# A change to a kernel

A Trainium2 kernel in raw Bass. Each change is traced through the code before it is run; then its result is given, and at the end why.

## The inputs

From the reference program:

~~~python
kernel_name = 'mk_adaln_ffn_d1_seqx_r4_4a0a41'
~~~

The reference program's inputs, by name, type and shape:

~~~text
x: float32 [2, 1024, 256]
cond_1024: float32 [2, 256]
L0_cond_Wx: float32 [256, 256]
L0_cond_Wh: float32 [256, 256]
L0_cond_b: float32 [256]
L0_ffn_gate_w: float32 [8, 256]
L0_ffn_wg: float32 [8, 1024, 256]
L0_ffn_wu: float32 [8, 1024, 256]
L0_ffn_wd: float32 [8, 256, 1024]
~~~

## The kernel

This version passes the check below. Parts that the changes do not touch are left out, as marked.

~~~python
from contextlib import ExitStack
import concourse.bass as bass
from concourse import mybir
F32 = mybir.dt.float32
F16 = mybir.dt.float16
I32 = mybir.dt.int32
ALU = mybir.AluOpType
ACT = mybir.ActivationFunctionType
AX = mybir.AxisListType
P = 128
SCALE = 16.0
NEG = -3.0e38
PAD = 8
TURN_ROWS_AT = (3, 4)
TANH_AT, RANK_AT, X_HI_AT = 12, 14, 22
TICKS = 19
FIRST = 32
START, PERIOD, HALF_T = 208 + FIRST, 24, 12
R = 64
WIDE, WIDE_FIRST = 30, 6
FRONT_AT = range(FIRST + 25, FIRST + 121, 12)
UNITS, FIRST_UNITS, FIRST_STEPS = 14, 24, 6
SILU_AT, HI_AT = (2, 8), (5, 11)
MUL_AT, LO_AT = (4, 10), (6, 0)
YT_AT, WEIGH_AT, X_OUT_AT = 12, (15, 18), (21, 22)
Y_TURN_AT, X_TURN_AT = (13, 14), (19, 20)
SLICE_AT, TAKE_AT, SHIFT_AT, PASS_AT = (7, 8, 9, 11), 19, (13, 14), 15
ADD_AT, SCATTER_AT = (16, 22), (0, 3, 6, 9)
EXTRA = 2
LAST_SCATTERS = (-10, -6, -4, -1)
def build(nc, xT, x, h0T, wx, wh, bias, gateT, w_all, tok0, out):
    B, T, D = x.shape
    H = wh.shape[0]
    E = gateT.shape[2]
    KC = H // P
    TOK = B * T
    STEPS = P // B
    N = T + FIRST
    NBLK = -(-N // STEPS)
    WCOL = w_all.shape[2]
    INNER = WCOL // (3 * KC)
    IC = INNER // P
    HC = IC // 2
    GU = KC * 2 * INNER
    QW = HC * R
    CHUNK = 512
    NCH = E * WCOL // CHUNK
    RING = 4
    REGION = TOK + P
    ROWP = H + PAD
    RT = 22
    NPAIR = (N - START) // PERIOD
    DYN = NPAIR + EXTRA
    J = E // 2
    W = 2 * TOK // R + J
    WL = W + 1
    BIG = 1.0e6
    SEEDS = -(-STEPS // 3) * 2 * B
    assert KC == 2 and B == 2 and HC * R * 2 == 512 and (N - START) % PERIOD == 0 and START - FIRST > 2 * NCH
    assert 2 * HC * KC * 3 == 2 * HALF_T * 2 and PERIOD == 2 * HALF_T and STEPS * B == P
    assert FIRST * B == R and N - (NBLK - 1) * STEPS == FIRST
    rows_dram = nc.dram_tensor("expert_rows", (E * REGION, ROWP), F32, kind="Internal").ap()
    rows_by_expert = rows_dram.rearrange("(e s) c -> s e c", e=E)
    w_cols = w_all.rearrange("p e c -> p (e c)")
    def pair_of(n):
        return divmod(n - START, PERIOD)
    def busy_act(n):
        p, o = pair_of(n)
        if p < -1 or (p == -1 and o not in X_OUT_AT):
            return False
        return o % HALF_T in SILU_AT + HI_AT or o in X_OUT_AT + WEIGH_AT + (YT_AT,)
    def rows_at(blk):
        return [tt for tt in range(5, STEPS) if not busy_act(blk * STEPS + tt)][:4]
    def late(blk):
        return max(1, rows_at(blk)[3] + 1 - RANK_AT)
    def first(blk):
        return 0 if blk else FIRST
    def x_hi_at(blk):
        if blk == 0:
            return FIRST + 3
        return [tt for tt in range(X_HI_AT, STEPS) if not busy_act(blk * STEPS + tt)][0]
    def scatter_steps(blk):
        n = blk * STEPS + TICKS + 1 + late(blk)
        if blk == NBLK - 1:
            return [max(n, N + k) for k in LAST_SCATTERS]
        return [m for m in range(n, n + 2 * PERIOD) if (m - START) % PERIOD in SCATTER_AT][:4]
    def count_step(blk):
        return scatter_steps(blk)[0] - 1 if blk == NBLK - 1 else scatter_steps(blk)[3] - 3
    def scattered(groups):
        return 64 * groups - 32 * (groups > 0) - 32 * (groups == NBLK)
    def pieces(blk):
        return (2, 3) if blk == 1 else (0, 1) if blk == NBLK else (0, 1, 2, 3)
    def slice_step(p):
        return START + (p - 1) * PERIOD + SLICE_AT[0]
    def counted(p):
        n = slice_step(p)
        return sum(count_step(blk) < n for blk in range(1, NBLK))
    with ExitStack() as ctx:
        def sb(name, shape, dt):
            return ctx.enter_context(nc.sbuf_tensor(name, shape, dt))
        def ps(name, shape, dt):
            return ctx.enter_context(nc.psum_tensor(name, shape, dt))
        def sem(name):
            return ctx.enter_context(nc.semaphore(name))
        w_hi = sb("w_hi", [P, E, WCOL], F16)
        w_lo = sb("w_lo", [P, E, WCOL], F16)
        w_hi_cols = w_hi[:].rearrange("p e c -> p (e c)")
        w_lo_cols = w_lo[:].rearrange("p e c -> p (e c)")
        ident32 = sb("ident32", [P, P], F32)
        ident16 = sb("ident16", [P, P], F16)
        tri = sb("tri", [P, P], F16)
        all1 = sb("all1", [P, P], F16)
        wh_hi = sb("wh_hi", [P, 2, H], F16)
        wh_lo = sb("wh_lo", [P, 2, H], F16)
        wh_hi_cols = wh_hi[:].rearrange("p k n -> p (k n)")
        early = sb("early", [P, 4 * H + P], F32)
        wx_hi = early[:, 0:H].bitcast(F16).rearrange("p (k n) -> p k n", k=2)
        wx_lo = early[:, H:2 * H].bitcast(F16).rearrange("p (k n) -> p k n", k=2)
        xt = early[:, 2 * H:3 * H].rearrange("p (k n) -> p k n", k=2)
        x_hi = early[:, 3 * H:3 * H + P].bitcast(F16).rearrange("p (k n) -> p k n", k=2)
        x_lo = early[:, 3 * H + P:4 * H].bitcast(F16).rearrange("p (k n) -> p k n", k=2)
        b_sb = sb("b_sb", [P, 2], F32)
        seed_cols = early[:, 4 * H:4 * H + SEEDS]
        seed = seed_cols.rearrange("p (t c b) -> p t c b", c=2, b=B)
        h0 = sb("h0", [P, 2, B], F32)
        hi = sb("hi", [P, 2, 2, P], F16)
        lo = sb("lo", [P, 2, 2, P], F16)
        h32 = sb("h32", [P, 8], F32)
        gate_hi = sb("gate_hi", [P, 2, E], F16)
        gate_lo = sb("gate_lo", [P, 2, E], F16)
        rev = sb("rev", [P, E], F32)
        base = sb("base", [P, E], F32)
        seen = sb("seen", [P, 2, E], F16)
        lg = sb("lg", [P, E], F32)
        lg2 = sb("lg2", [P, E], F32)
        pick = sb("pick", [P, E], F32)
        oh1 = sb("oh1", [P, E], F32)
        oh2 = sb("oh2", [P, E], F32)
        chosen = sb("chosen", [P, E], F16)
        here = sb("here", [P, 2], F32)
        rank = sb("rank", [P, E], F32)
        st = sb("st", [P, 8], F32)
        slot = sb("slot", [R, 2, 2], I32)
        tok = sb("tok", [P, 1], F32)
        rows = sb("rows", [P, 2, ROWP], F32)
        rows16 = rows[:, :, 0:H].bitcast(F16)
        meta = rows[:, :, H:H + 2]
        pad = sb("pad", [P, ROWP], F32)
        trash = sb("trash", [P, 1], F32)
# ... lines 150 to 192 left out
        bank = [ps(f"bank{n}", [P, 512], F32) for n in range(8)]
        xw = bank[0:3]
# ... lines 195 to 215 left out
        s_zh = sem("hi_products_done")
        s_clr = sem("xw_seeded")
# ... lines 218 to 220 left out
        s_pre = sem("preact")
        s_hi = sem("h_hi")
        s_h32 = sem("h_full")
        s_lo = sem("h_lo")
# ... lines 225 to 247 left out
        s_sil = sem("silu_done")
        s_hid = sem("hidden_done")
        s_hhi = sem("hT_hi_done")
        s_hlo = sem("hT_lo_done")
        s_d = sem("down_done")
        s_yt = sem("yT_copied")
        s_yb = sem("y_turned")
        s_y = sem("y_weighed")
        s_scat = sem("y_added")
        s_scat_last = sem("y_added_last")
        block = ctx.enter_context(nc.Block())
        def preact(n):
            blk, t = divmod(n, STEPS)
            c = blk % 2 * P + t // 3 * 2 * B
            return xw[n % 3][:, c:c + 2 * B]
        def fixed(v):
            return isinstance(v, int)
        def wide(p):
            return fixed(p) and p < WIDE
        def expert(p, half):
            return (p + WIDE_FIRST) % E if wide(p) else 2 * (p % (E // 2)) + half
        def parts(p):
            return p if wide(p) else 2 * p - WIDE
        LISTED, ENDS = 13, 10
        def end_of(eng, j):
            return eng.value_load(ends[0:1, j:j + 1], min_val=1 + j, max_val=W) + DYN
        def end_of_all(eng):
            eng.wait_ge(s_ls, ENDS)
            return end_of(eng, J - 1)
        def split_of(blk, tt):
            n = blk * STEPS + tt - 4 - FIRST
            return n if 0 <= n < 2 * NCH else None
        def half_stage(n):
            return stage[:, n // 2 % RING, (n % 2) * CHUNK // 2:(n % 2 + 1) * CHUNK // 2]
        @block.sync
        def _(sp):
# ... lines 284 to 289 left out
            def load_x(blk):
                sp.wait_ge(s_xlo, blk)
                sp.dma_start(xt, xT[:, :, blk * P:(blk + 1) * P]).then_inc(s_x, 16)
            def load_chunk(c):
                if c >= RING:
                    sp.wait_ge(s_cl, 2 * (c - RING + 1))
                sp.dma_start(stage[:, c % RING], w_cols[:, c * CHUNK:(c + 1) * CHUNK]).then_inc(s_st[c % RING], 16)
            def load_pair(p, groups):
                sp.wait_ge(s_sc, scattered(groups))
                sp.wait_ge(s_row, p + 1 if fixed(p) else set_count)
                if not fixed(p) or p > 0:
                    sp.wait_ge(s_xtp, 2 * p if fixed(p) else turned_count)
                    sp.wait_ge(s_tk, 3 * p if fixed(p) else taken_count)
                for half in range(2):
                    row = sp.value_load(row_now[0:1, half:half + 1], min_val=0, max_val=E * REGION - R)
                    sp.dma_start(xrow[half * R:(half + 1) * R, :], rows_dram[bass.ds(row, R), :]).then_inc(s_xrow, 16)
            sp.wait_ge(s_prep, 5)
            for c in range(RING):
# ... lines 308 to 311 left out
            for n in range(FIRST, N):
# ... lines 313 to 320 left out
                if n == START + 1:
                    sp.dma_start(out[0:TOK, :], x.rearrange("b t d -> (b t) d")).then_inc(s_acc, 16)
                    sp.dma_start(out[TOK:TOK + P, :], pad[:, 0:H]).then_inc(s_acc, 16)
                if tt == max(X_HI_AT, first(blk)) + 8 and blk + 2 < NBLK:
                    load_x(blk + 2)
                if o == SLICE_AT[1] and p >= -1:
# ... lines 327 to 329 left out
            for p in range(NPAIR + 1, DYN):
                load_pair(p, NBLK - 1)
            load_pair(DYN, NBLK)
            end = end_of_all(sp)
            set_count = sp.alloc_register("set_count")
# ... lines 335 to 339 left out
            with sp.Fori(DYN + 1, end + 1) as p:
                load_pair(p, NBLK)
                sp.reg_add(set_count, set_count, 1)
                sp.reg_add(turned_count, turned_count, 2)
# ... lines 344 to 346 left out
        def _(pe):
            def xw_mm(blk, r, n):
                m, k = n // 6, n // 3 % 2
                w, xpart = ((wx_hi, x_hi), (wx_hi, x_lo), (wx_lo, x_hi))[n % 3]
                t0 = (r - blk * STEPS) % 3
                steps = len(range(t0, STEPS, 3))
                c = blk % 2 * P
                dst = xw[r][:, c:c + P].rearrange("p (t c b) -> p t c b", c=2, b=B)[:, 0:steps, m, :]
                mv = xpart[:, k, :].rearrange("p (t b) -> p t b", b=B)[:, t0:STEPS:3, :]
                return pe.matmul(dst, w[:, k, m * P:(m + 1) * P], mv, start=False, stop=False, skip_group_check=True)
            def next_xw(blk, tt):
                each = 1 if blk else 2
                n = tt - x_hi_at(blk) - 2
                if n == 0:
                    pe.wait_ge(s_xlo, blk + 2)
                if 0 <= n < 36 // each:
                    for k in range(each):
                        mm = xw_mm(blk + 1, (blk * STEPS + tt + 2) % 3, n // 3 * each + k)
                    if n == 36 // each - 1:
                        mm.then_inc(s_xw, 1)
                    return each
                return 0
            def hi_products(n):
                blk, tt = divmod(n - 1, STEPS)
                pe.wait_ge(s_hi, n - FIRST + 1)
                for w in (wh_hi, wh_lo):
                    for m in range(2):
                        for k in range(2):
                            mm = pe.matmul(preact(n)[:, B * m:B * m + B], w[:, k, m * P:(m + 1) * P],
                                           hi[:, blk % 2, k, B * tt:B * tt + B], start=False, stop=False,
                                           skip_group_check=True)
                mm.then_inc(s_zh, 1)
            def logits(i, g):
                if g > 0:
                    pe.wait_ge(s_cnt, g)
                else:
                    pe.wait_ge(s_prep, 5)
                n = 0
                for k in range(2):
                    for hp, gp in ((hi, gate_hi), (hi, gate_lo), (lo, gate_hi)):
                        mm = pe.matmul(p_lg, hp[:, i, k, :], gp[:, k, :], start=(n == 0), stop=(n == 5))
                        n += 1
                mm.then_inc(s_lg, 1)
            def turn_rows(i, g, part):
                pe.wait_ge(s_rt, g * RT + 1)
                src = lo if part else hi
                for k in range(2):
                    c = part * H + k * P
                    mm = pe.transpose(p_rows[:, c:c + P], src[:, i, k, :], ident16[:])
                mm.then_inc(s_tr, 1)
            def ranks(i, g):
                pe.wait_ge(s_rows, g * 4 + 4)
                pe.wait_ge(s_rt, g * RT + 13)
                pe.matmul(p_rank, tri[:], chosen[:], start=True, stop=False)
                pe.matmul(p_rank, all1[:], seen[:, i, :], start=False, stop=True)
                pe.matmul(p_cnt, all1[:], seen[:, 1 - i, :], start=False, stop=True,
                          skip_group_check=True).then_inc(s_rk, 1)
            def route(i, g, tt):
                blk = g + 1
                if tt == 0:
                    logits(i, g)
                    return 6
                if tt in TURN_ROWS_AT:
                    turn_rows(i, g, TURN_ROWS_AT.index(tt))
                    return 4
                if tt == RANK_AT + late(blk):
                    ranks(i, g)
                    return 3
                return 0
            def turn_x(p, part):
                if part == 0:
                    pe.wait_ge(s_xrow, 32 * (p + 1))
                    if not fixed(p) or p > 1:
                        pe.wait_ge(s_y, parts(p - 1))
                for c in range(KC * part, KC * part + KC):
                    mm = pe.transpose(p_x[:, c * P:(c + 1) * P], xrow16[:, c * P:(c + 1) * P], ident16[:])
                mm.then_inc(s_xtp, 1)
            def turn_y(p, m):
                if m == 0:
                    pe.wait_ge(s_yt, p + 1)
                    pe.wait_ge(s_xt, 2 * p + 4)
                mm = pe.transpose(p_y[:, m * P:(m + 1) * P], yT[:, m * P:(m + 1) * P], ident32[:])
                if m == 1:
                    mm.then_inc(s_yb, 1)
            def gate_up(p, half, e, up, g, n0, n1):
                q = 2 * p + half
# ... lines 433 to 449 left out
                if n1 == each * 3 * KC:
                    mm.then_inc(s_u if up else s_g, 1)
            def down(p, half, e, g, n0, n1):
                q = 2 * p + half
# ... lines 454 to 461 left out
                for n in range(n0, n1):
# ... lines 463 to 466 left out
                    mm = pe.matmul(p_yT[:, a:a + cols], w[:, e, col:col + P],
                                   part[half][:, g * QW + c * cols:g * QW + (c + 1) * cols], start=(opens and n == 0),
                                   stop=(closes and n % 6 == 5 and c == each - 1), skip_group_check=True)
                if n1 == each * 6:
                    mm.then_inc(s_d, 1)
            def keep_warm(dst, n):
                while n > 0:
                    pe.matmul(dst[:, 0:min(n, 4) * R], wh_hi[:, 0, 0:P], wh_hi_cols[:, 0:min(n, 4) * R],
                              start=False, stop=True, skip_group_check=True)
                    n -= 4
            def heavy(n):
                return pair_of(n)[1] in Y_TURN_AT + X_TURN_AT or (n >= STEPS and n % STEPS in (0,) + TURN_ROWS_AT)
            def tile(p, o, n):
                half, w = divmod(o, HALF_T)
                part, sub = divmod(w, 2)
                fewer = HALF_T + 2 * (heavy(n ^ 1) - heavy(n))
                n0, n1 = (2 * HALF_T - fewer, 2 * HALF_T) if sub else (0, fewer)
                pq, hq = (p, 0) if half else (p - 1, 1)
                t = pq if part in (2, 5) else p
                if t < 0:
                    return 0
                if wide(t):
                    m0, m1 = n0 // 2, n1 // 2
                else:
                    m0, m1 = n0, n1
                if part in (2, 5):
                    down(pq, hq, expert(pq, hq), part // 3, m0, m1)
                else:
                    gate_up(p, half, expert(p, half), int(part in (1, 4)), part // 3, m0, m1)
                return n1 - n0
            def free_cols(o):
                part = o % HALF_T // 2
                if part in (2, 5):
                    return p_yT[:, 2 * P:4 * P]
                dst = p_u if part in (1, 4) else p_g
                return dst[:, 0:QW] if part // 3 else dst[:, QW:2 * QW]
            def step(blk, i, tt):
                n = blk * STEPS + tt
                p, o = pair_of(n)
                last = blk == NBLK - 1
                pi, pt = (i, tt - 1) if tt else (1 - i, STEPS - 1)
                if not last and tt - first(blk) in (2, 3, 4):
                    pe.wait_ge(s_clr, 3 * blk + tt - first(blk) + 2)
                if n + 1 < N:
                    hi_products(n + 1)
                else:
                    pe.wait_ge(s_hi, T + 1)
                pe.wait_ge(s_lo, n - FIRST + 1)
                for m in range(2):
                    for k in range(2):
                        mm = pe.matmul(preact(n)[:, B * m:B * m + B], wh_hi[:, k, m * P:(m + 1) * P],
                                       lo[:, pi, k, B * pt:B * pt + B], start=False, stop=False, skip_group_check=True)
                mm.then_inc(s_pre, 1)
                units = 0
                if p >= 0:
                    units += tile(p, o, n)
                if not last:
                    units += next_xw(blk, tt)
                if blk:
                    units += route(1 - i, blk - 1, tt)
                if p >= 1 and o in Y_TURN_AT:
                    turn_y(p - 1, Y_TURN_AT.index(o))
                    units += 4
                if p >= -1 and o in X_TURN_AT:
                    turn_x(p + 1, X_TURN_AT.index(o))
                    units += 4
                if p >= 0:
                    keep_warm(free_cols(o), (FIRST_UNITS if n < START + FIRST_STEPS else UNITS) - units)
            pe.wait_ge(s_c, 1)
            for r in range(3):
                mm = pe.matmul(xw[r][:, 0:2 * P].rearrange("p (a c) -> p a c", a=2), all1[:],
                               all1[:].unsqueeze(1).to_broadcast([P, 2, P]), start=True, stop=True,
                               skip_group_check=True)
            mm.then_inc(s_bits, 1)
            for n in range(15):
                pe.matmul(bank[(3, 4, 6)[n % 3]][:].rearrange("p (a c) -> p a c", a=4), all1[:],
                          all1[:].unsqueeze(1).to_broadcast([P, 4, P]), start=True, stop=True, skip_group_check=True)
            pe.wait_ge(s_whi, 1)
            pe.wait_ge(s_prep, 2)
            pe.wait_ge(s_xlo, 1)
            pe.wait_ge(s_clr, 3)
            for r in range(3):
                for n in range(12):
                    mm = xw_mm(0, r, n)
            mm.then_inc(s_xw, 1)
            pe.wait_ge(s_whi, 2)
            pe.wait_ge(s_prep, 3)
            pe.wait_ge(s_cp, 5)
            hi_products(FIRST)
            for n in range(FIRST, N):
                step(n // STEPS, n // STEPS % 2, n % STEPS)
            ALL = HC * 6
            def finish_pair(p, e):
                for g in range(2):
                    down(p, 1, e, g, 0, ALL)
            def both(p, half, e, g):
                for up in range(2):
                    gate_up(p, half, e, up, g, 0, ALL)
            def whole_pair(p, j, between=None):
                ea, eb = 2 * j, 2 * j + 1
                both(p, 0, ea, 0)
                for m in range(2):
                    turn_y(p - 1, m)
                both(p, 0, ea, 1)
                both(p, 1, eb, 0)
                if between is not None:
                    between()
                both(p, 1, eb, 1)
# ... lines 575 to 578 left out
                finish_pair(p, eb)
            g = NBLK - 1
            pe.wait_ge(s_hi, T + 1)
            pe.wait_ge(s_lo, T + 1)
            logits(g % 2, g)
            finish_pair(NPAIR - 1, expert(NPAIR - 1, 1))
# ... lines 585 to 587 left out
            ends_of = [pe.alloc_register(f"end_of_loop{j}") for j in range(J - 1)]
            to = []
            def load_ends():
                pe.wait_ge(s_ls, ENDS)
                three = pe.value_load(ends2[0:1, 1:2], min_val=1, max_val=(W << 16) + (W << 8) + W)
                last = end_of(pe, J - 1)
                for j, reg in enumerate(ends_of):
                    if j:
                        pe.reg_alu(reg, three, 8 * j, ALU.logical_shift_right)
                        pe.reg_alu(reg, reg, 255, ALU.bitwise_and)
                    else:
                        pe.reg_alu(reg, three, 255, ALU.bitwise_and)
                    to.append(pe.snap(reg, donate=True, min_val=1 + j, max_val=W) + DYN)
                to.append(last)
# ... lines 602 to 610 left out
        def _(act):
            def copy_rows(g, n):
                act.wait_ge(s_tr, g * 2 + 2)
                if n == 0 and g > 0:
                    act.wait_ge(s_sc, scattered(g))
                cols = slice((n % 2) * H, (n % 2 + 1) * H)
                act.copy(rows16[:, n // 2, cols], p_rows[:, cols]).then_inc(s_rows, 1)
            def tanh_weight(g):
                act.wait_ge(s_rt, g * RT + 10)
                act.activation(st[:, 6:7], st[:, 5:6], ACT.Tanh, scale=0.5 / SCALE).then_inc(s_tanh, 1)
            def x_out(p, part):
                act.wait_ge(s_xtp, 2 * p + 2)
                if not fixed(p):
                    act.wait_ge(s_u, 4 * p)
                elif p > 1:
                    act.wait_ge(s_u, 4 * p - 4)
                xs = x_Tb if fixed(p) and p < DYN and p % 2 else x_Ta
                act.copy(xs[:, KC * part:KC * (part + 1), :].rearrange("p c t -> p (c t)"),
                         p_x[:, KC * part * P:KC * (part + 1) * P]).then_inc(s_xt, 1)
            def silu(p, half, g):
                q = 2 * p + half
                act.wait_ge(s_g, 2 * q + g + 1)
                if not fixed(q) or q:
                    act.wait_ge(s_hlo, 2 * q + g - 1)
                act.activation(hid[:, g * QW:(g + 1) * QW], p_g[:, g * QW:(g + 1) * QW],
                               ACT.Silu, scale=1 / SCALE).then_inc(s_sil, 1)
            def hidden_hi(p, half, g):
                q = 2 * p + half
                act.wait_ge(s_hid, 2 * q + g + 1)
                if not fixed(q) or q > 1:
                    act.wait_ge(s_d, 2 * q + g - 3)
                act.copy(hT_hi[half][:, g * QW:(g + 1) * QW], hid[:, g * QW:(g + 1) * QW]).then_inc(s_hhi, 1)
            def copy_yT(p):
                act.wait_ge(s_d, 4 * p + 4)
                if not fixed(p) or p:
                    act.wait_ge(s_yb, p)
                act.copy(yT, p_yT[:, 0:2 * P]).then_inc(s_yt, 1)
            def weigh(p, half):
                if half == 0:
                    act.wait_ge(s_yb, p + 1)
                    act.wait_ge(s_yb, p + 1)
                act.wait_ge(s_mt, 2 * parts(p) + 2 * half + 2)
                part = slice(0, P) if wide(p) else slice(half * R, (half + 1) * R)
                act.activation(y_sb[part, :], p_y[part, :], ACT.Copy,
                               scale=weight_now[part, 0:1]).then_inc(s_y, 1)
            def split(n):
                c, cols = n // 2, slice(n * CHUNK // 2, (n + 1) * CHUNK // 2)
                act.wait_ge(s_st[c % RING], 16 * (c // RING + 1))
                act.activation(w_hi_cols[:, cols], half_stage(n), ACT.Copy, scale=SCALE).then_inc(s_ch, 1)
            def hi_of(n):
                blk, tt = divmod(n, STEPS)
                act.wait_ge(s_zh, n - FIRST + 1)
                src = preact(n).rearrange("p (c b) -> p c b", c=2)
                act.activation(hi[:, blk % 2, :, B * tt:B * tt + B], src, ACT.Tanh, scale=1 / SCALE).then_inc(s_hi, 1)
            def step(blk, i, tt):
                n = blk * STEPS + tt
                p, o = pair_of(n)
                if n + 1 < N:
                    hi_of(n + 1)
                act.wait_ge(s_pre, n - FIRST + 1)
                act.activation(h32[:, 4 * (tt % 2):4 * (tt % 2) + 4], preact(n), ACT.Tanh,
                               scale=1 / SCALE).then_inc(s_h32, 1)
                if p >= 0:
                    half, w = divmod(o, HALF_T)
                    if p == 0 and o == SILU_AT[0]:
                        act.wait_ge(s_cl, 2 * NCH)
                    if w in SILU_AT:
                        silu(p, half, SILU_AT.index(w))
                    if w in HI_AT:
                        hidden_hi(p, half, HI_AT.index(w))
                    if p >= 1 and o == YT_AT:
                        copy_yT(p - 1)
                    if p >= 1 and o in WEIGH_AT and (o == WEIGH_AT[0] or not wide(p - 1)):
                        weigh(p - 1, WEIGH_AT.index(o))
                if p >= -1 and o in X_OUT_AT:
                    x_out(p + 1, X_OUT_AT.index(o))
                if blk:
                    if tt in rows_at(blk):
                        copy_rows(blk - 1, rows_at(blk).index(tt))
                    if tt == TANH_AT:
                        tanh_weight(blk - 1)
                if blk < NBLK - 1 and tt == x_hi_at(blk):
                    act.wait_ge(s_x, 16 * (blk + 2))
                    act.wait_ge(s_xw, blk + 1)
                    act.copy(x_hi, xt).then_inc(s_xhi, 1)
                if split_of(blk, tt) is not None:
                    split(split_of(blk, tt))
            act.dma_start(wh_sb, wh.rearrange("(k p) n -> p k n", p=P)).then_inc(s_wh, 16)
            act.wait_ge(s_c, 1)
            act.activation(st[:, 7:8], all1[:, 0:1], ACT.Silu)
            act.wait_ge(s_wx, 32)
            act.activation(wx_hi, wx_sb, ACT.Copy, scale=SCALE).then_inc(s_whi, 1)
            act.wait_ge(s_x, 16)
            act.copy(x_hi, xt).then_inc(s_xhi, 1)
            act.wait_ge(s_wh, 16)
            act.activation(wh_hi[:], wh_sb, ACT.Copy, scale=SCALE).then_inc(s_whi, 1)
            act.wait_ge(s_h0, 16)
            act.copy(hi[:, 0, :, R - B:R], h0[:]).then_inc(s_hi, 1)
            hi_of(FIRST)
            for n in range(FIRST, N):
                step(n // STEPS, n // STEPS % 2, n % STEPS)
            def nothing(n):
                pass
            def whole_pair(p, between=nothing):
                silu(p, 0, 0)
                between(0)
                hidden_hi(p, 0, 0)
                silu(p, 0, 1)
                between(1)
                weigh(p - 1, 0)
                hidden_hi(p, 0, 1)
                silu(p, 1, 0)
                weigh(p - 1, 1)
                between(2)
# ... lines 725 to 729 left out
                copy_yT(p)
            g = NBLK - 1
            def rows_and_weight(n):
                if n < 2:
                    copy_rows(g, 2 * n)
                    copy_rows(g, 2 * n + 1)
                else:
                    tanh_weight(g)
# ... lines 738 to 747 left out
        def _(v):
            def present(g):
                return here[:, 0:1] if g == 0 else here[:, 1:2] if g == NBLK - 1 else None
            def route(i, g, tick):
                def done(k):
                    v.wait_ge(s_rt, g * RT + k)
                def op(o):
                    o.then_inc(s_rt, 1)
# ... lines 756 to 825 left out
            def count(g):
                v.wait_ge(s_rk, g + 1)
                v.tensor_tensor(have[:], p_cnt, base[:], ALU.add).then_inc(s_cnt, 1)
            def make_slice(p, k, es=None):
                if es is None:
                    es = slice(expert(p, 0), expert(p, 1) + 1)
# ... lines 832 to 834 left out
                if k == 0:
# ... lines 836 to 839 left out
                    if fixed(p):
                        v.wait_ge(s_cnt, NBLK if p == DYN else NBLK - 1 if p > NPAIR else counted(p))
                    v.scalar_tensor_tensor(out=upto2[:], in0=begin, scalar=float(P if wide(p) else R), in1=limit,
                                           op0=ALU.add, op1=ALU.min).then_inc(s_sl, 1)
                elif k == 1:
                    v.wait_ge(s_sl, 5 * p + 1)
                    if wide(p):
                        v.tensor_tensor(row_now[:], upto2[0:1, :], row_off[:], ALU.add).then_inc(s_row, 1)
                    else:
                        v.tensor_scalar(row_now[:], upto2[0:1, :], -float(R), None, ALU.add).then_inc(s_row, 1)
                    v.tensor_tensor(pos2[:], upto2[:], in_wide[:] if wide(p) else in_half[:], ALU.add).then_inc(s_sl, 1)
                elif k == 2:
                    v.wait_ge(s_sl, 5 * p + 2)
                    v.tensor_tensor(val2[:], pos2[:], begin, ALU.is_ge).then_inc(s_sl, 1)
                else:
                    v.wait_ge(s_sl, 5 * p + 3)
                    v.tensor_reduce(valid[:], val2[:], AX.X, ALU.add).then_inc(s_sl, 1)
                    v.tensor_copy(taken[:, es], upto2[:, 0:1] if wide(p) else upto2[:]).then_inc(s_sl, 1)
            def whole_slice(p, es=None):
                for k in range(4):
                    make_slice(p, k, es)
            def listed_slice(p):
                j = v.value_load(which[0:1, bass.ds(p - DYN, 1)], min_val=0, max_val=J - 1)
                whole_slice(p, bass.ds(j * 2, 2))
            def make_list(k):
                e3 = early[:, 0:J * J].rearrange("p (i j) -> p i j", i=J)
                if k == 0:
                    v.wait_ge(s_cnt, NBLK)
                    v.wait_ge(s_sl, 5 * DYN)
                    o = v.scalar_tensor_tensor(out=need[:], in0=have[:], scalar=float(R - 1), in1=taken[:],
# ... lines 870 to 900 left out
            def times_up(p, half, g):
                q = 2 * p + half
                v.wait_ge(s_sil, 2 * q + g + 1)
                v.wait_ge(s_u, 2 * q + g + 1)
                part = hid[:, g * QW:(g + 1) * QW]
                v.scalar_tensor_tensor(out=part, in0=p_u[:, g * QW:(g + 1) * QW], scalar=1 / SCALE, in1=part,
                                       op0=ALU.mult, op1=ALU.mult).then_inc(s_hid, 1)
            def hidden_lo(p, half, g):
                q = 2 * p + half
                v.wait_ge(s_hhi, 2 * q + g + 1)
                cols = slice(g * QW, (g + 1) * QW)
                v.tensor_tensor(hT_lo[half][:, cols], hid[:, cols], hT_hi[half][:, cols],
                                ALU.subtract).then_inc(s_hlo, 1)
            def take(p):
                v.wait_ge(s_xrow, 32 * (p + 1))
                v.tensor_scalar(off_row[:], xrow[:, H:H + 1], trash[:, 0:1], None, ALU.subtract).then_inc(s_tk, 1)
                if not fixed(p) or p:
                    v.wait_ge(s_mv, p)
                v.tensor_copy(meta_in[:, 1:2], xrow[:, H + 1:H + 2]).then_inc(s_tk, 1)
                v.wait_ge(s_tk, 3 * p + 1)
                v.wait_ge(s_sl, 5 * p + 4)
                v.scalar_tensor_tensor(out=meta_in[:, 0:1], in0=off_row[:], scalar=valid[:, 0:1], in1=trash[:],
                                       op0=ALU.mult, op1=ALU.add).then_inc(s_tk, 1)
            def pass_on(p):
                v.wait_ge(s_tk, 3 * p + 3)
                if not fixed(p) or p:
                    v.wait_ge(s_mt, 2 * parts(p))
                v.tensor_copy(meta_mid[:], meta_in[:]).then_inc(s_mv, 1)
# ... lines 929 to 941 left out
            def split(n):
                v.wait_ge(s_ch, n + 1)
                cols = slice(n * CHUNK // 2, (n + 1) * CHUNK // 2)
                v.scalar_tensor_tensor(out=w_lo_cols[:, cols], in0=half_stage(n), scalar=SCALE,
                                       in1=w_hi_cols[:, cols], op0=ALU.mult, op1=ALU.subtract).then_inc(s_cl, 1)
            def tile(p, o):
                half, w = divmod(o, HALF_T)
                if p >= 0 and w in MUL_AT:
                    times_up(p, half, MUL_AT.index(w))
                if p >= 0 and w == LO_AT[0]:
                    hidden_lo(p, half, 0)
                if w == LO_AT[1] and (p > 0 or (p == 0 and half)):
                    hidden_lo(p if half else p - 1, 1 - half, 1)
                if o in SLICE_AT:
                    make_slice(p + 1, SLICE_AT.index(o))
                if p >= 1 and o in SHIFT_AT and (o == SHIFT_AT[0] or not wide(p - 1)):
                    shift(p - 1, SHIFT_AT.index(o))
                if p >= 0 and o == PASS_AT:
                    pass_on(p)
                if o == TAKE_AT:
                    take(p + 1)
            def step(blk, i, tt):
                n = blk * STEPS + tt
                p, o = pair_of(n)
                last = blk == NBLK - 1
                v.wait_ge(s_h32, n - FIRST + 1)
                v.tensor_tensor(lo[:, i, :, B * tt:B * tt + B],
                                h32[:, 4 * (tt % 2):4 * (tt % 2) + 4].rearrange("p (c b) -> p c b", c=2),
                                hi[:, i, :, B * tt:B * tt + B], ALU.subtract).then_inc(s_lo, 1)
                if tt - first(blk) < 3 and not last:
                    v.tensor_copy(xw[n % 3][:, (1 - i) * P:(1 - i) * P + SEEDS], seed_cols).then_inc(s_clr, 1)
                if not last and tt == x_hi_at(blk) + 1:
                    v.wait_ge(s_xhi, blk + 2)
                    v.tensor_tensor(x_lo, xt, x_hi, ALU.subtract).then_inc(s_xlo, 1)
                if tt and split_of(blk, tt - 1) is not None:
                    split(split_of(blk, tt - 1))
                if tt == 0 and blk and split_of(blk - 1, STEPS - 1) is not None:
                    split(split_of(blk - 1, STEPS - 1))
                if p >= -1:
                    tile(p, o)
                if blk:
                    tick = tt if tt < RANK_AT else tt - late(blk)
                    if tt < RANK_AT or tick >= RANK_AT:
                        route(1 - i, blk - 1, tick)
                    if n == count_step(blk):
                        count(blk - 1)
                if n >= N - 4:
                    make_slice(NPAIR + 1, n - (N - 4))
            v.memset(all1[:], 1.0).then_inc(s_c, 1)
            v.memset(seen[:], 0.0).then_inc(s_c, 1)
            v.memset(rows[:, :, H:], 0.0)
            for half in range(2):
                v.memset(here[half * R:(half + 1) * R, 1 - half:2 - half], 1.0)
# ... lines 995 to 997 left out
            v.wait_ge(s_wx, 32)
            v.tensor_scalar(seed, b_sb[:].unsqueeze(1).unsqueeze(3).to_broadcast([P, SEEDS // (2 * B), 2, B]),
                            SCALE, None, ALU.mult).then_inc(s_prep, 1)
            v.wait_ge(s_prep, 1)
            v.wait_ge(s_bits, 1)
            for r in range(3):
                v.tensor_copy(xw[r][:, 0:SEEDS], seed_cols).then_inc(s_clr, 1)
            v.wait_ge(s_whi, 1)
            v.scalar_tensor_tensor(out=wx_lo, in0=wx_sb, scalar=SCALE, in1=wx_hi,
                                   op0=ALU.mult, op1=ALU.subtract).then_inc(s_prep, 1)
            v.wait_ge(s_xhi, 1)
            v.tensor_tensor(x_lo, xt, x_hi, ALU.subtract).then_inc(s_xlo, 1)
            v.wait_ge(s_whi, 2)
            v.scalar_tensor_tensor(out=wh_lo[:], in0=wh_sb, scalar=SCALE, in1=wh_hi[:],
                                   op0=ALU.mult, op1=ALU.subtract).then_inc(s_prep, 1)
            v.wait_ge(s_hi, 1)
            v.tensor_tensor(lo[:, 0, :, R - B:R], h0[:], hi[:, 0, :, R - B:R], ALU.subtract).then_inc(s_lo, 1)
            v.wait_ge(s_gate, 32)
            v.tensor_scalar(gate_hi[:], gate_sb, SCALE, None, ALU.mult).then_inc(s_prep, 1)
            v.wait_ge(s_prep, 4)
            v.scalar_tensor_tensor(out=gate_lo[:], in0=gate_sb, scalar=SCALE, in1=gate_hi[:],
# ... lines 1019 to 1021 left out
            v.tensor_copy(in_half[0:R, 0:1], hrow[0:R, 0:1]).then_inc(s_c, 1)
            v.tensor_scalar(in_wide[0:R, 0:1], hrow[0:R, 0:1], -float(R), None, ALU.add).then_inc(s_c, 1)
            v.tensor_scalar(in_wide[R:P, 1:2], hrow[R:P, 0:1], -float(R), None, ALU.add).then_inc(s_c, 1)
            v.tensor_scalar(in_half[R:P, 1:2], hrow[R:P, 0:1], -float(R), None, ALU.add).then_inc(s_c, 1)
            v.tensor_copy(taken[:], base[:]).then_inc(s_c, 1)
            v.wait_ge(s_c, 7)
            for n in range(FIRST, N):
                step(n // STEPS, n // STEPS % 2, n % STEPS)
            def nothing(n):
                pass
# ... lines 1032 to 1051 left out
            def lists(k0, k1):
                for k in range(k0, k1):
                    make_list(k)
# ... lines 1055 to 1059 left out
            def count_and_place(n):
                if n == 5:
                    count(g)
                    for tick in (15, 16, 17):
                        route(g % 2, g, tick)
                if n == 6:
                    route(g % 2, g, 18)
                    route(g % 2, g, 19)
                    lists(0, 1)
                    whole_slice(DYN, slice(0, 2))
            def list_pairs(n):
                if n >= 1:
                    lists((1, 2, 3, 4, 5, 9)[n - 1], (2, 3, 4, 5, 9, LISTED)[n - 1])
# ... lines 1073 to 1082 left out
        def _(pool):
            def iota(out, pattern, base_, mult=0):
                return pool.iota(out, pattern, base=base_, channel_multiplier=mult,
                                 allow_small_or_imprecise_dtypes=True)
# ... lines 1087 to 1107 left out
            iota(hcol[:], [[1, WL]], 0).then_inc(s_padc, 1)
            def scatter_rows(blk, n, at=None):
                half, k = divmod(n, 2)
                if at is not None:
                    pool.wait_ge(s_hi, at - FIRST + 1)
                pool.wait_ge(s_rt, RT * blk)
                pool.indirect_dma_start(rows_dram, bass.IndirectOffsetOnAxis(ap=slot[:, half, k:k + 1], axis=0),
                                        rows[half * R:(half + 1) * R, k, :], None).then_inc(s_sc, 16)
            def add_half(p, half, weighed, added, s=s_scat):
                pool.wait_ge(s_acc, 32)
                pool.wait_ge(s_y, weighed)
                pool.wait_ge(s_scat, added)
                part = slice(half * R, (half + 1) * R)
                pool.indirect_dma_start(out, bass.IndirectOffsetOnAxis(ap=place_now[:, half:half + 1], axis=0),
                                        y_sb[part, :], None, compute_op=ALU.add).then_inc(s, 16)
            def add_static(p, half):
                if not wide(p):
                    add_half(p, half, parts(p) + half + 1, 16 * parts(p) + 16 * half)
                elif half == 0:
                    pool.wait_ge(s_acc, 32)
                    pool.wait_ge(s_y, parts(p) + 1)
                    pool.wait_ge(s_scat, 16 * parts(p))
                    pool.indirect_dma_start(out, bass.IndirectOffsetOnAxis(ap=place_wide[:, 0:1], axis=0),
                                            y_sb[:], None, compute_op=ALU.add).then_inc(s_scat, 16)
            for n in range(FIRST, N):
                blk, tt = divmod(n, STEPS)
# ... lines 1134 to 1159 left out
def kernel(x, cond_1024, L0_cond_Wx, L0_cond_Wh, L0_cond_b, L0_ffn_gate_w, L0_ffn_wg, L0_ffn_wu, L0_ffn_wd):
# ... lines 1161 to 1168 left out
    def chunks(m):
        return np.ascontiguousarray(m.reshape(kc, P, *m.shape[1:]).swapaxes(0, 1))
# ... lines 1171 to 1186 left out
    args = [nc.dram_tensor(k, v.shape, mybir.dt.from_np(v.dtype), kind="ExternalInput").ap() for k, v in arrays.items()]
    out = nc.dram_tensor("out", (b * t + P, d), F32, kind="ExternalOutput").ap()
# ... lines 1189 to 1192 left out
~~~

## The check

Each version is built for the chip and then run in the instruction-level simulator with its race detector on. The run must end, and the outputs must be finite and agree with the reference within bounds. A version can fail by a data race, a semaphore race, a deadlock, NaN or inf, wrong values, a read of memory that it has not written, or a refusal by the build. The simulator fills memory that was never written with NaN and refuses most reads of bytes that still belong to an earlier tile. The race detector takes semaphore waits and drains, with what follows from them, as order. Queue order serves between TensorE's matmuls and transposes, except in the row-tile case below; on another engine it does not order a compute instruction's write after an earlier compute instruction's read, whatever the distance. It also counts as data races, when nothing orders them, two engines on one PSUM bank and 32-partition quadrant, reads included; two matmuls from different row tiles of one tiling mode into one bank and quadrant; and two Pool instructions in which different Q7 cores both read or both write the same 16 partitions, the cores being counted from each operand's start partition. A wait on an engine's compute instruction covers its earlier compute instructions. Most reads of SBUF or PSUM bytes last written under another tensor's name are refused, padding included.

## Change 1, to the kernel above

~~~diff
--- before.py
+++ after.py
@@ -12,7 +12,8 @@
 NEG = -3.0e38
 PAD = 8
 TURN_ROWS_AT = (3, 4)
-TANH_AT, RANK_AT, X_HI_AT = 12, 14, 22
+TANH_AT, RANK_AT, X_HI_AT = 12, 14, 16
+LEAD = 3
 TICKS = 19
 FIRST = 32
 START, PERIOD, HALF_T = 208 + FIRST, 24, 12
@@ -78,7 +79,10 @@
     def x_hi_at(blk):
         if blk == 0:
             return FIRST + 3
-        return [tt for tt in range(X_HI_AT, STEPS) if not busy_act(blk * STEPS + tt)][0]
+        copies = rows_at(blk)
+        at = [tt for tt in range(X_HI_AT, STEPS) if tt not in copies and not busy_act(blk * STEPS + tt)][0]
+        assert at + 2 + 36 <= STEPS - LEAD
+        return at
     def scatter_steps(blk):
         n = blk * STEPS + TICKS + 1 + late(blk)
         if blk == NBLK - 1:
@@ -123,9 +127,8 @@
         seed_cols = early[:, 4 * H:4 * H + SEEDS]
         seed = seed_cols.rearrange("p (t c b) -> p t c b", c=2, b=B)
         h0 = sb("h0", [P, 2, B], F32)
-        hi = sb("hi", [P, 2, 2, P], F16)
-        lo = sb("lo", [P, 2, 2, P], F16)
-        h32 = sb("h32", [P, 8], F32)
+        state = sb("state", [P, 2, 2, 2, P], F16)
+        lo, hi = state[:, 0], state[:, 1]
         gate_hi = sb("gate_hi", [P, 2, E], F16)
         gate_lo = sb("gate_lo", [P, 2, E], F16)
         rev = sb("rev", [P, E], F32)
@@ -260,6 +263,20 @@
             blk, t = divmod(n, STEPS)
             c = blk % 2 * P + t // 3 * 2 * B
             return xw[n % 3][:, c:c + 2 * B]
+        def state_at(n):
+            blk, t = divmod(n, STEPS)
+            return blk % 2, B * t
+        def h32_at(n):
+            return xw[(n + 1) % 3][:, 2 * P:2 * P + 2 * B]
+        def seeds(n):
+            blk, t = divmod(n, STEPS)
+            return blk < NBLK - 1 and t - first(blk) < 3
+        def two(first, second):
+            step = second.offset - first.offset
+            if step < 0:
+                return None
+            rows, cols = first.ap
+            return bass.AP(first.tensor, first.offset, [list(rows), [step, 2], list(cols)])
         def fixed(v):
             return isinstance(v, int)
         def wide(p):
@@ -359,6 +376,7 @@
                 n = tt - x_hi_at(blk) - 2
                 if n == 0:
                     pe.wait_ge(s_xlo, blk + 2)
+                    pe.wait_ge(s_clr, 3 * blk + 6)
                 if 0 <= n < 36 // each:
                     for k in range(each):
                         mm = xw_mm(blk + 1, (blk * STEPS + tt + 2) % 3, n // 3 * each + k)
@@ -366,16 +384,43 @@
                         mm.then_inc(s_xw, 1)
                     return each
                 return 0
-            def hi_products(n):
-                blk, tt = divmod(n - 1, STEPS)
-                pe.wait_ge(s_hi, n - FIRST + 1)
-                for w in (wh_hi, wh_lo):
+            def product(out, w, m, k, moving):
+                return pe.matmul(out, w[:, k, m * P:(m + 1) * P], moving, start=False, stop=False,
+                                 skip_group_check=True)
+            def before(n, m):
+                return preact(n)[:, B * m:B * m + B]
+            def col(part, n, k):
+                i, c = state_at(n)
+                return part[:, i, k, c:c + B]
+            def ahead(n, ws):
+                for w in ws:
                     for m in range(2):
                         for k in range(2):
-                            mm = pe.matmul(preact(n)[:, B * m:B * m + B], w[:, k, m * P:(m + 1) * P],
-                                           hi[:, blk % 2, k, B * tt:B * tt + B], start=False, stop=False,
-                                           skip_group_check=True)
+                            mm = product(before(n, m), w, m, k, col(hi, n - 1, k))
                 mm.then_inc(s_zh, 1)
+            def state_products(n):
+                leads = n + LEAD < N
+                if leads:
+                    pe.wait_ge(s_hi, n + LEAD - FIRST + 1)
+                pe.wait_ge(s_lo, n - FIRST + 1)
+                for m in range(2):
+                    for k in range(2):
+                        mv = two(col(lo, n - 1, k), col(hi, n + LEAD - 1, k)) if leads else None
+                        to = two(before(n, m), before(n + LEAD, m)) if leads else None
+                        if leads and to is None:
+                            product(before(n + LEAD, m), wh_hi, m, k, col(hi, n + LEAD - 1, k))
+                        if to is None:
+                            mm = product(before(n, m), wh_hi, m, k, col(lo, n - 1, k))
+                        else:
+                            mm = product(to, wh_hi, m, k, mv)
+                mm.then_inc(s_pre, 1)
+            def low_weights(n):
+                pe.wait_ge(s_hi, n - FIRST + 1)
+                for m in range(2):
+                    for k in range(2):
+                        mm = product(before(n, m), wh_lo, m, k, col(hi, n - 1, k))
+                if seeds(n - 2):
+                    mm.then_inc(s_zh, 1)
             def logits(i, g):
                 if g > 0:
                     pe.wait_ge(s_cnt, g)
@@ -504,19 +549,9 @@
                 n = blk * STEPS + tt
                 p, o = pair_of(n)
                 last = blk == NBLK - 1
-                pi, pt = (i, tt - 1) if tt else (1 - i, STEPS - 1)
-                if not last and tt - first(blk) in (2, 3, 4):
-                    pe.wait_ge(s_clr, 3 * blk + tt - first(blk) + 2)
-                if n + 1 < N:
-                    hi_products(n + 1)
-                else:
-                    pe.wait_ge(s_hi, T + 1)
-                pe.wait_ge(s_lo, n - FIRST + 1)
-                for m in range(2):
-                    for k in range(2):
-                        mm = pe.matmul(preact(n)[:, B * m:B * m + B], wh_hi[:, k, m * P:(m + 1) * P],
-                                       lo[:, pi, k, B * pt:B * pt + B], start=False, stop=False, skip_group_check=True)
-                mm.then_inc(s_pre, 1)
+                state_products(n)
+                if n + 2 < N:
+                    low_weights(n + 2)
                 units = 0
                 if p >= 0:
                     units += tile(p, o, n)
@@ -552,7 +587,9 @@
             pe.wait_ge(s_whi, 2)
             pe.wait_ge(s_prep, 3)
             pe.wait_ge(s_cp, 5)
-            hi_products(FIRST)
+            for n in range(FIRST, FIRST + LEAD):
+                pe.wait_ge(s_hi, n - FIRST + 1)
+                ahead(n, (wh_hi, wh_lo) if n < FIRST + 2 else (wh_hi,))
             for n in range(FIRST, N):
                 step(n // STEPS, n // STEPS % 2, n % STEPS)
             ALL = HC * 6
@@ -658,18 +695,18 @@
                 act.wait_ge(s_st[c % RING], 16 * (c // RING + 1))
                 act.activation(w_hi_cols[:, cols], half_stage(n), ACT.Copy, scale=SCALE).then_inc(s_ch, 1)
             def hi_of(n):
-                blk, tt = divmod(n, STEPS)
-                act.wait_ge(s_zh, n - FIRST + 1)
+                i, c = state_at(n)
                 src = preact(n).rearrange("p (c b) -> p c b", c=2)
-                act.activation(hi[:, blk % 2, :, B * tt:B * tt + B], src, ACT.Tanh, scale=1 / SCALE).then_inc(s_hi, 1)
+                act.activation(hi[:, i, :, c:c + B], src, ACT.Tanh, scale=1 / SCALE).then_inc(s_hi, 1)
             def step(blk, i, tt):
                 n = blk * STEPS + tt
                 p, o = pair_of(n)
-                if n + 1 < N:
-                    hi_of(n + 1)
+                if blk < NBLK - 1 and tt - first(blk) in (1, 2, 3):
+                    act.wait_ge(s_clr, 3 * blk + tt - first(blk) + 3)
                 act.wait_ge(s_pre, n - FIRST + 1)
-                act.activation(h32[:, 4 * (tt % 2):4 * (tt % 2) + 4], preact(n), ACT.Tanh,
-                               scale=1 / SCALE).then_inc(s_h32, 1)
+                act.activation(h32_at(n), preact(n), ACT.Tanh, scale=1 / SCALE).then_inc(s_h32, 1)
+                if n + LEAD < N:
+                    hi_of(n + LEAD)
                 if p >= 0:
                     half, w = divmod(o, HALF_T)
                     if p == 0 and o == SILU_AT[0]:
@@ -706,7 +743,9 @@
             act.activation(wh_hi[:], wh_sb, ACT.Copy, scale=SCALE).then_inc(s_whi, 1)
             act.wait_ge(s_h0, 16)
             act.copy(hi[:, 0, :, R - B:R], h0[:]).then_inc(s_hi, 1)
-            hi_of(FIRST)
+            for n in range(FIRST, FIRST + LEAD):
+                act.wait_ge(s_zh, n - FIRST + 1)
+                hi_of(n)
             for n in range(FIRST, N):
                 step(n // STEPS, n // STEPS % 2, n % STEPS)
             def nothing(n):
@@ -966,10 +1005,11 @@
                 last = blk == NBLK - 1
                 v.wait_ge(s_h32, n - FIRST + 1)
                 v.tensor_tensor(lo[:, i, :, B * tt:B * tt + B],
-                                h32[:, 4 * (tt % 2):4 * (tt % 2) + 4].rearrange("p (c b) -> p c b", c=2),
+                                h32_at(n).rearrange("p (c b) -> p c b", c=2),
                                 hi[:, i, :, B * tt:B * tt + B], ALU.subtract).then_inc(s_lo, 1)
-                if tt - first(blk) < 3 and not last:
-                    v.tensor_copy(xw[n % 3][:, (1 - i) * P:(1 - i) * P + SEEDS], seed_cols).then_inc(s_clr, 1)
+                if seeds(n):
+                    v.wait_ge(s_zh, LEAD + 3 * blk + tt - first(blk) + 1)
+                    v.tensor_copy(xw[(n + 2) % 3][:, (1 - i) * P:(1 - i) * P + SEEDS], seed_cols).then_inc(s_clr, 1)
                 if not last and tt == x_hi_at(blk) + 1:
                     v.wait_ge(s_xhi, blk + 2)
                     v.tensor_tensor(x_lo, xt, x_hi, ALU.subtract).then_inc(s_xlo, 1)
~~~

### Trace

1. Hunks in order.
 - `X_HI_AT` 22→16, `LEAD = 3`, and `x_hi_at` now skips row-copy steps.
 - `hi`, `lo` become views of `state`; the SBUF `h32` goes.
 - New helpers: `state_at`, `h32_at` (PSUM bank (n+1)%3, columns 256..259), `seeds`, `two`.
 - `next_xw` gains a `s_clr` wait.
 - `hi_products` becomes `ahead`, `state_products`, `low_weights`; `s_zh` is incremented only at start and at seeding steps.
 - PE `step` loses its `s_clr` waits and per-step high products.
 - Prologues on PE and ACT run three states ahead.
 - ACT `hi_of` loses its `s_zh` wait and runs as `hi_of(n + LEAD)` after the h32 activation, with a new `s_clr` wait.
 - DVE reads h32 from PSUM, seeds bank (n+2)%3 and waits on `s_zh`.

2. Does the `x_hi_at` assert hold? 64 mod 24 = 16, so block phases are 0, 16, 8. Phase 0: copies at tt 6,7,9,10, at = 16. Phase 16: copies 8,9,11,12; tt 16 is offset 8, busy; at = 17. Phase 8: copies 8, 11, 16 are among the first four with 5; at = 17. Block 1 precedes all busy steps, at = 16. The bound is at ≤ 23. Block 0 takes 18 trips, steps 37..54. Products end before tt 61, where `state_products` first touches the next block. `x_hi` is still guarded by `act.wait_ge(s_xw, blk + 1)`, and the load at tt 24 follows `x_lo` through `s_xlo`.

3. Is `two` legal? `lo` starts at 0 and `hi` 512 elements later in a row. Even when the buffer index falls from 1 to 0 the step stays positive (512 − 256 − at most 126). For the output, n and n+3 share bank n%3; inside a block the step is 4 columns. From buffer 1 to 0 it is negative, `to` is None and two separate products are issued. Partition dim stays first; four output columns stay in one bank. Bits over columns 0..255 were set by the `s_bits` matmuls, so accumulation holds.

4. Startup counts. `s_hi` is 1 after h0, and `hi_of(n)` makes it n−FIRST+2. `ahead(32)` waits 1 and gives `s_zh` 1; `hi_of(32)` waits 1; and so on to `s_zh` 3, `s_hi` 4. `state_products(32)` waits 32+3−32+1 = 4, which is `hi_of(34)`. `ahead(34)` lacks `wh_lo`, and `low_weights(34)` in step 32 supplies it. No deadlock here.

5. Does h32 in PSUM collide? After `s_pre(n)` ACT reads bank n, writes bank n+1, then reads bank n (mod 3). PE in the rest of step n writes bank n+2 (`low_weights(n+2)`, `next_xw`). DVE reads bank n+1 for `lo(n)`; PE returns to bank n+1 only after `pe.wait_ge(s_lo, n - FIRST + 1)` of the next trip, which is `lo(n)`. Earlier PE writes to bank n+1 in step n−1 precede `s_pre(n)`. The write is fp32, and the DVE subtraction has just one PSUM input. Closed.

6. Seeds. At DVE step n with k = tt−first, the wait is 3+3·blk+k+1. PE adds one to `s_zh` in `low_weights(n+2)` when `seeds(n)`, matching: block 0, k=0 gives 4. ACT's earlier reads of bank (n+2)%3 precede h32(n), which DVE awaited. `s_clr` becomes 3·blk+k+4; ACT in the next step waits 3·blk+(k+1)+3, equal, before writing that bank. PE reaches the bank again in `state_products(n+2)` after `lo(n+1)`, behind the seed copy. `next_xw` waits 3·blk+6, all three seeds.

7. Is the value scheme sound? `hi` follows its own approximate recurrence, now without `wh_lo`; `lo = h32 - hi` absorbs the difference. The full preactivation still receives Whi·hi, Wlo·hi and Whi·lo before `s_pre`. A larger `lo` costs a little precision, which looks harmless for a contracting recurrence.

8. Is `hi_of(n+3)` safe against reuse of the state buffer? It enters the other buffer at tt 61, after `s_pre` of that step, which follows `logits` at tt 0 and `turn_rows` at 3 and 4. Yes.

9. Middle trip of `low_weights(n+2)` against `hi_of(n+2)`. The latter runs in ACT step n−1 and reads `preact(n+2)`; the former adds to those same four columns in PE step n. What orders them is `state_products(n)`: `if leads: pe.wait_ge(s_hi, n + LEAD - FIRST + 1)`, i.e. n−FIRST+4, exactly `hi_of(n+2)`. `low_weights(n+2)`'s own wait is only n+2−FIRST+1, which is `hi_of(n+1)`. So safety rests on `leads`.

10. Last trips. PE step N−4: leads, waits `s_hi` ≥ N−FIRST, i.e. `hi_of(N−2)`. ACT step N−4: waits `s_pre`, activates h32(N−4), then issues `hi_of(N−1)` since N−4+3 < N, raising `s_hi` to N−FIRST+1. PE step N−3: `leads` is N < N, false, so there is no `s_hi` wait. It waits `s_lo` ≥ N−2−FIRST, i.e. `lo(N−4)`. Then N−3+2 < N, so `low_weights(N-1)` runs; its wait is `s_hi` ≥ N−FIRST, already met by `hi_of(N−2)`. It writes `preact(N−1)`.

11. Does anything else put `hi_of(N−1)` first? `lo(N−4)` waits on `s_h32`, signalled by the h32 activation that stands before `hi_of(N−1)` on ACT, so the chain stops one instruction short. A wait covers earlier instructions, not the next one. PE's tail of step N−4 is at offset 20: `turn_x` part 1 has no wait, `turn_y` is absent, and no rank or transpose of rows falls at tt 28 on the printed schedule. The waits in `gate_up` are left out; its unit there is the up product of the second half, whose own silu is only issued at that ACT step, and nothing printed suggests a wait on it. `state_products(N−2)` would cover the read, but comes after.

12. Consequence: ACT reads `preact(N−1)` while PE may add to the same bytes, in the same bank and all quadrants. The PSUM page of the Trainium skill says such an overlap of TensorE write and ScalarE read raises a collision and calls for a semaphore guard by bank and quadrant. Numerically `lo` would mask the small shift, so wrong values are less likely than the detector's report.

13. Weighing: block borders, seeds, operand shapes and counts close. The unordered pair at the tail, `hi_of(N-1)` against `low_weights(N-1)`, exists by semaphore counts on every schedule, unless an unseen `gate_up` wait covers it. The expected result is a data race on a PSUM bank.

Verdict before the run: it fails with a data race (chance of passing: 12 in 100).

### Result

The version failed with a data race.

~~~text
PsumBankConflict: PSUM bank conflict (core 0): PE WRITE(bank2) and the earlier Activation READ(bank2) both use PSUM bank 2, partitions 0-31, and nothing orders them: the earlier instruction is Activation instruction #2746 and engine PE is only synchronized with Activation instructions through #2745.
Prior Instruction I-27724 : ACT Activation out=[dt.float16@state_set+574:[[1024, 128], [128, 2], [1, 2]]] in=[dt.float32@bank2_set+40:[[512, 128], [1, 4]], 0, 0.0625, 0] func=ActivationFunctionType.Tanh  update:S[h_hi]++1
Current Instruction I-20552 :  PE Matmult wait:S[h_hi]>=1024 out=[dt.float32@bank2_set+40:[[512, 128], [1, 2]]] in=[dt.float16@state_set+572:[[1024, 128], [1, 2]], dt.float16@wh_lo_set:[[512, 128], [1, 128]]] start_tensor_calc=False stop_tensor_calc=False tile_size=(128, 128) tile_position=(0, 0) 
~~~

## Trying a fix

Steps 9 to 12 found this. With T = 1024, `low_weights(1055)` waits `S[h_hi]>=1024`, met by `hi_of(1054)`. Activation #2746 is `hi_of(1055)`, reading bank2_set+40; PE, ordered only through #2745, writes there. The wait must count one more.

~~~diff
--- before.py
+++ after.py
@@ -416,5 +416,5 @@
                 mm.then_inc(s_pre, 1)
             def low_weights(n):
-                pe.wait_ge(s_hi, n - FIRST + 1)
+                pe.wait_ge(s_hi, n - FIRST + 2)
                 for m in range(2):
                     for k in range(2):
~~~

`hi_of(n)` raises `s_hi` to n−FIRST+2, so each `low_weights(n)` now follows the read of its own columns. For N−1 the count is T+1, the final one, issued in Activation's step N−4 after a `s_pre` that PE has already signalled, so no cycle arises. Earlier trips already have this wait through `leads`. A conflict in the left-out tail or a value error from the rougher `hi` could still show, but most of the run had passed. Chance of passing: 85 in 100.

The patched version passed the check.

The run confirms that this pair was the whole fault. The patch cures it, since PE now writes after the read; it was not run on a chip. It adds no order on trips with `leads`, where `state_products` already waits for that count, and gives up only the faulty tail overlap. "The wait must count one more" is too strong: an unconditional wait in `state_products`, capped at T + 1, is another place.

## Why change 1 failed

A wait orders PE behind the instruction that makes its count and earlier ones only, so a PSUM write must be ordered after the last earlier read of its bank and quadrants by another engine, whichever columns that read took; here that read is `hi_of(N-1)`, of the very same columns. The earlier kernel finished both weight parts before `s_zh` released `hi_of`; the change dropped that.

The PSUM page of the Trainium skill says such an overlap raises `PSUM_COLLISION`, with status 1004 and mostly wrong read data: a chip would be harmed whenever the two overlap.

The trace in hindsight. The trace's forecast was right. Step 10 decided it, with step 11 showing that the `lo(N-4)` chain stops one Activation instruction short.

One claim in step 2 is false. For phase 8 it says "copies 8, 11, 16 are among the first four with 5; at = 17". That holds from block 5 on, but block 2 has that phase and lies at steps 128 to 191, before any busy step, so its copies are 5, 6, 7, 8 and `at` is 16. Likewise block 3, of phase 0, has no busy step before tt 45, so its copies are 5, 6, 7, 8 and not 6, 7, 9, 10; its `at` is 16 as stated. The assert still holds. The step's "the load at tt 24" is also wrong for block 0, whose load is at tt 40, since `max(X_HI_AT, first(blk)) + 8` takes 32 there; the `s_xlo` wait covers it all the same.

Step 11 left the unprinted `gate_up` waits open; the result shows that none ordered this pair. The pass of the patched version supports the closings of steps 3 to 8 in the simulator only.

To carry over. When a software-pipelined loop makes a wait conditional on a lead that ends before the loop does, recount the last trips: each remaining PSUM write must still be ordered, by its own wait or by a chain of waits, after the last earlier read of that bank and quadrant by another engine, not just after the instruction before it.
